# A change to a kernel

A Trainium2 kernel in raw Bass. Each change is traced through the code before it is run; then its result is given, and at the end why.

## The inputs

The reference program's inputs, by name, type and shape:

~~~text
L0_attn_x: float32 [4, 1024, 256]
L0_attn_c_attn_w: float32 [768, 256]
L0_attn_c_attn_b: float32 [768]
L0_attn_q2l_w: float32 [32, 16]
L0_attn_q2l_b: float32 [32]
L0_attn_kv2l_w: float32 [32, 16]
L0_attn_kv2l_b: float32 [32]
L0_attn_l2o_w: float32 [16, 32]
L0_attn_l2o_b: float32 [16]
L0_attn_wqk_w: float32 [32, 32]
L0_attn_wqk_b: float32 [32]
L0_attn_cproj_w: float32 [256, 256]
L0_attn_cproj_b: float32 [256]
L0_ffn_w_qkv: float32 [256, 768]
L0_ffn_w_o: float32 [256, 256]
L0_ffn_g1: float32 [256]
L0_ffn_b1: float32 [256]
L0_ffn_wg: float32 [256, 8]
L0_ffn_w1: float32 [8, 256, 1024]
L0_ffn_bb1: float32 [8, 1024]
L0_ffn_w2: float32 [8, 1024, 256]
L0_ffn_bb2: float32 [8, 256]
L0_ffn_g2: float32 [256]
L0_ffn_b2: float32 [256]
~~~

## The kernel

This version passes the check below. Parts that the changes do not touch are left out, as marked.

~~~python
from contextlib import ExitStack
import concourse.bass as bass
from concourse import mybir
import numpy as np
F32 = mybir.dt.float32
F32R = mybir.dt.float32r
BF16 = mybir.dt.bfloat16
FP16 = mybir.dt.float16
U32 = mybir.dt.uint32
ALU = mybir.AluOpType
ACT = mybir.ActivationFunctionType
AX = mybir.AxisListType
P = 128
B, T, C = 4, 1024, 256
H, HD, L = 16, 16, 32
NH = B * H
E, F = 8, 1024
CC = C // P
CH = 512
NT = CH // P
KB = T // P
TT = B * T // P
# ... lines 23 to 25 left out
PACKS = {
    "latent": dict(
# ... lines 28 to 35 left out
        wv=CC * C,
# ... lines 37 to 44 left out
    "block": dict(
# ... lines 46 to 51 left out
        before=P,
# ... lines 53 to 69 left out
def attention_constants(i):
# ... lines 71 to 88 left out
    return {
# ... lines 90 to 97 left out
        "wv": w[2 * C:].T.reshape(CC, P, C).transpose(1, 0, 2),
# ... lines 99 to 105 left out
def block_constants(i):
    chunks = lambda a: a.reshape(CC, P, -1).transpose(1, 0, 2)
    f = lambda n: i["L0_ffn_" + n]
    out = {
        "wqkv2": chunks(f("w_qkv")), "wo2": chunks(f("w_o")), "wg": chunks(f("wg")),
        "ident": np.eye(P, dtype=np.float32), "eps": np.full((P, 1), EPS, np.float32),
        "before": np.triu(np.ones((P, P), np.float32), 1), "ones": np.ones((P, P), np.float32),
# ... lines 113 to 118 left out
    return np.stack([np.cos(angle), np.sin(angle)], 1).astype(np.float32)
def over_chunks(eng, chunk):
    for half in range(2):
        chunk(0, half, half == 0)
# ... lines 123 to 128 stand in the diff
    def sbuf(self, name, shape, dt=F32):
        return self.ctx.enter_context(self.nc.sbuf_tensor(name, shape, dt))
    def psum(self, name, shape, dt=F32):
        return self.ctx.enter_context(self.nc.psum_tensor(name, shape, dt))
# ... lines 133 to 139 left out
def compose_weights(nc, t, packed, cst, rope_dram, rope, wlat, blat, wout, cout):
# ... lines 141 to 149 left out
    with nc.Block() as block:
# ... lines 151 to 156 left out
        def _(pe):
            pe.wait_ge(loaded, 48)
            step = 0
            for w in range(2):
                for g in range(2):
                    if step >= 2:
                        pe.wait_ge(moved, step - 1)
                    for cc in range(CC):
                        last = nc.tensor.matmul(ps[step % 2][:, cc * C:(cc + 1) * C], rows[w][:, g, cc * P:(cc + 1) * P],
                                                to_latent[w].rearrange("p e m -> p (e m)"), start=True, stop=True)
                    last.then_inc(made, 1)
                    step += 1
            pe.wait_ge(moved, step - 1)
# ... lines 170 to 174 left out
            step += 1
            for hg in range(4):
                pe.wait_ge(moved, step - 1)
                nc.tensor.matmul(ps[step % 2][:, 0:C], l2o[:, hg, :], cproj[:, hg // 2, :], start=True, stop=True).then_inc(made, 1)
                step += 1
            pe.wait_ge(moved, step)
            for g in range(2):
# ... lines 182 to 184 left out
                step += 1
            pe.wait_ge(moved, step - 1)
# ... lines 187 to 192 left out
        def _(dve):
            step = 0
            for w in range(2):
                for g in range(2):
                    dve.wait_ge(made, step + 1)
                    nc.vector.tensor_copy(wlat[:, :, w, :, g, :],
                                          ps[step % 2][:, :].rearrange("p (c e m) -> p c e m", c=CC, e=2)).then_inc(moved, 1)
                    step += 1
            dve.wait_ge(made, step + 1)
# ... lines 202 to 206 left out
            step += 1
            for hg in range(4):
                dve.wait_ge(made, step + 1)
                nc.vector.tensor_copy(t1[:, hg, :], ps[step % 2][:, 0:C]).then_inc(moved, 1)
                step += 1
            for g in range(2):
                dve.wait_ge(made, step + 1)
                nc.vector.tensor_copy(wout[:, g, :], ps[g][:, 0:C]).then_inc(moved, 1)
                step += 1
            dve.wait_ge(made, step + 1)
            nc.vector.tensor_tensor(cout[:, :], ps[0][:, 0:C], c("cproj_bias"), ALU.add).then_inc(moved, 1)
def latent_projections(nc, t, x, cst, rope, wlat, blat, qk, vs):
    ps_t = [t.psum(f"lp_t{n}", [P, CH]) for n in range(2)]
    ps_pair = [[t.psum(f"lp_pair{n}{e}", [P, CH]) for e in range(2)] for n in range(2)]
# ... lines 221 to 227 stand in the diff
    rstd = t.sbuf("lp_rstd", [P, NT])
    prod = t.sbuf("lp_prod", [P, 4, CH])
    rot = t.sbuf("lp_rot", [P, 2, 2, CH])
    out = t.sbuf("lp_out", [P, 4, 2, 2, CH], F32R)
# ... lines 232 to 234 left out
    xn_ready, turned, xT_ready = (t.sem("lp_" + n) for n in ("xn_ready", "turned", "xT_ready"))
    pair_ready, products, rot_ready, q_ready = (t.sem("lp_" + n) for n in ("pair_ready", "products", "rot_ready", "q_ready"))
    hi_ready, lo_ready, v_ready, v_used, zeroed = (t.sem("lp_" + n) for n in ("hi_ready", "lo_ready", "v_ready", "v_used", "zeroed"))
    out_left = [t.sem(f"lp_out_left{r}") for r in range(4)]
# ... lines 239 to 241 left out
    wv = const(cst, "wv").rearrange("p (c n) -> p c n", c=CC)
    bv = const(cst, "bv").rearrange("p (h d) -> p h d", h=H)
    xt = x.rearrange("b (s j p) c -> (b s) p j c", s=2, p=P)
    chunks = 2 * B
    with nc.Block() as block:
        @block.sync
        def _(sp):
            for half in range(2):
                sp.dma_start(xc[:, half], xt[half]).then_inc(x_in[half], 16)
            def chunk(b, half, more):
                ck = 2 * b + half
                if more:
                    sp.wait_ge(xn_ready, NT * (ck + 1))
                    sp.dma_start(xc[:, half], xt[bass.ds(ck + 2, 1)].rearrange("a p j c -> p (a j) c")).then_inc(x_in[half], 16)
                for r in range(4):
                    w, g = r // 2, r % 2
                    sp.wait_ge(lo_ready, 2 * (4 * ck + r + 1))
                    for hl in range(2):
                        for e in range(2):
                            dst = qk[w][hl][bass.ds(b * H + g * 8, 8), e * HD:(e + 1) * HD, half * CH:(half + 1) * CH]
                            sp.dma_start(dst, out[:, r, hl, e, :].bitcast(F32)).then_inc(out_left[r], 16)
                sp.wait_ge(v_used, NT * (ck + 1))
                for j in range(NT):
                    kb = half * NT + j
                    dst = vs[bass.ds(b * H, H), :, kb * 2 * HD:(kb + 1) * 2 * HD].rearrange("h p e -> p h e")
                    sp.dma_start(dst, vt[:, j]).then_inc(v_left, 16)
            with sp.Fori(0, B - 1) as b:
                for half in range(2):
                    chunk(b, half, True)
            for half in range(2):
                chunk(B - 1, half, False)
            for r in range(4):
                sp.wait_ge(out_left[r], 16 * 4 * chunks)
            sp.wait_ge(v_left, 16 * NT * chunks)
        @block.vector
# ... lines 277 to 283 stand in the diff
                    nc.vector.bn_stats(stats[:, j], xc[:, half, j, :]).then_inc(stats_done, 1)
                dve.wait_ge(stats_done, NT * (ck + 1))
                nc.vector.memset(std[:, :], 0.0)
                for j in range(NT):
                    nc.vector.bn_aggr(mv[:, j], stats[:, j]).then_inc(var_ready, 1)
                dve.wait_ge(std_ready, ck + 1)
                nc.vector.reciprocal(rstd[:, :], std[:, :]).then_inc(rstd_ready, 1)
                dve.wait_ge(rstd_ready, ck + 1)
                if not first:
                    dve.wait_ge(turned, CC * ck)
# ... lines 294 to 301 stand in the diff
                        nc.vector.scalar_tensor_tensor(out=prod[:, k], in0=ps_pair[r % 2][e][:, :], scalar=blat[:, w, e, g:g + 1],
                                                       in1=table, op0=ALU.add, op1=ALU.mult).then_inc(products, 1)
                    dve.wait_ge(products, 4 * (n + 1))
                    nc.vector.tensor_tensor(rot[:, r % 2, 0], prod[:, 0], prod[:, 1], ALU.subtract).then_inc(rot_ready, 1)
                    nc.vector.tensor_tensor(rot[:, r % 2, 1], prod[:, 2], prod[:, 3], ALU.add).then_inc(rot_ready, 1)
                    dve.wait_ge(hi_ready, 2 * (n + 1))
# ... lines 308 to 316 left out
                    dve.wait_ge(zeroed, 2)
                else:
                    dve.wait_ge(v_left, 16 * NT * ck)
                for j in range(NT):
# ... lines 321 to 340 stand in the diff
                        act.wait_ge(rot_ready, 2 * (n + 1))
                    if not first:
                        act.wait_ge(out_left[r], 64 * ck)
                    for e in range(2):
                        if w == 0:
                            ins = nc.scalar.activation(out[:, r, 0, e, :], ps_q[e][:, :], ACT.Identity, bias=wqk_bias[:, e:e + 1])
# ... lines 347 to 364 stand in the diff
                    if not (first and r < 2):
# ... lines 366 to 372 stand in the diff
                    n = 4 * ck + r
                    pe.wait_ge(rot_ready, 2 * (n + 1))
                    if r == 1:
                        pe.wait_ge(lo_ready, 2 * n)
                    elif not first:
                        pe.wait_ge(lo_ready, 2 * (n - 2))
                    for o in range(2):
                        for e in range(2):
                            last = nc.tensor.matmul(ps_q[o][:, :], wqk[:, o, e, :], rot[:, r % 2, e], start=(e == 0), stop=(e == 1))
                    last.then_inc(q_ready, 1)
                pair(0)
                pair(1)
# ... lines 385 to 398 stand in the diff
    ps_p = [t.psum(f"mi_p{n}", [P, CH]) for n in range(4)]
    oc = t.sbuf("mi_o", [P, 2, NT, C])
    xc = t.sbuf("mi_x", [P, 2, NT, C])
    oT = t.sbuf("mi_oT", [P, CC, CH])
    nT = t.sbuf("mi_nT", [P, CC, CH])
# ... lines 404 to 411 left out
    out = t.sbuf("mi_out", [P, 4, 2, CH], F32R)
    vt = t.sbuf("mi_v", [P, NT, H, 2 * HD])
    names = ("turned", "oT_ready", "y_ready", "y_used", "nT_ready", "n_turned", "p_ready", "hi_ready", "lo_ready", "v_ready", "v_used",
             "yn_ready", "x1_ready", "n1_ready", "zeroed")
    turned, oT_ready, y_ready, y_used, nT_ready, n_turned, p_ready, hi_ready, lo_ready, v_ready, v_used, yn_ready, x1_ready, \
# ... lines 417 to 419 left out
    out_left = [t.sem(f"mi_out_left{r}") for r in range(4)]
# ... lines 421 to 427 left out
    chunks = 2 * B
    HG = H // 4
    with nc.Block() as block:
        @block.sync
        def _(sp):
# ... lines 433 to 439 left out
            def chunk(b, half, more):
                ck = 2 * b + half
                sp.wait_ge(x1_ready, ck + 1)
                if more:
                    load(b + 1, half)
                sp.dma_start(x1t[bass.ds(ck, 1)].rearrange("a p j c -> p (a j) c"), x1c[:, :, :]).then_inc(x1_left, 16)
                sp.wait_ge(n1_ready, NT * (ck + 1))
                sp.dma_start(n1t[bass.ds(ck, 1)].rearrange("a p j c -> p (a j) c"), n1c[:, :, :]).then_inc(n1_left, 16)
                for r in range(4):
                    w, g = r // 2, r % 2
                    sp.wait_ge(lo_ready, 4 * ck + r + 1)
                    for hl in range(2):
                        dst = qk[w][hl][bass.ds(b * H + g * 8, 8), 0:HD, half * CH:(half + 1) * CH]
                        sp.dma_start(dst, out[:, r, hl, :].bitcast(F32)).then_inc(out_left[r], 16)
                sp.wait_ge(v_used, 2 * (ck + 1))
                for j in range(NT):
                    kb = half * NT + j
                    dst = vs[bass.ds(b * H, H), :, kb * 2 * HD:(kb + 1) * 2 * HD].rearrange("h p e -> p h e")
                    sp.dma_start(dst, vt[:, j]).then_inc(v_left, 16)
            with sp.Fori(0, B - 1) as b:
                for half in range(2):
                    chunk(b, half, True)
            for half in range(2):
                chunk(B - 1, half, False)
            for r in range(4):
                sp.wait_ge(out_left[r], 16 * 2 * chunks)
# ... lines 466 to 469 left out
        def _(dve):
            nc.vector.memset(vt[:, :, :, HD + 1:], 0.0).then_inc(zeroed, 1)
            nc.vector.memset(vt[:, :, :, HD:HD + 1], 1.0).then_inc(zeroed, 1)
            def norm(ck, k, src, dst, ready):
# ... lines 474 to 478 left out
                    nc.vector.bn_aggr(mv[:, k, j], stats[:, k, j]).then_inc(var_ready[k], 1)
                dve.wait_ge(std_ready[k], ck + 1)
                nc.vector.reciprocal(rstd[:, k, :], std[:, k, :]).then_inc(rstd_ready[k], 1)
# ... lines 482 to 488 stand in the diff
                    nc.vector.tensor_tensor(y[:, 2 * k:2 * k + 2], ps_y[k][:, :].rearrange("p (j n) -> p j n", j=2),
                                            cout[:, :].unsqueeze(1).to_broadcast([P, 2, C]), ALU.add).then_inc(y_used, 1)
                dve.wait_ge(y_used, 2 * (ck + 1))
                norm(ck, 0, y, yn, yn_ready)
                dve.wait_ge(yn_ready, NT * (ck + 1))
                dve.wait_ge(x_in[half], 16 * (b + 1))
                if not first:
                    dve.wait_ge(x1_left, 16 * ck)
                nc.vector.tensor_tensor(x1c[:, :, :], xc[:, half], yn[:, :, :], ALU.add).then_inc(x1_ready, 1)
                dve.wait_ge(x1_ready, ck + 1)
# ... lines 499 to 504 stand in the diff
                    nc.vector.tensor_tensor(out[:, r, 1, :], ps_p[r][:, :], out[:, r, 0, :].bitcast(F32), ALU.subtract).then_inc(lo_ready, 1)
                if first:
                    dve.wait_ge(zeroed, 2)
                else:
                    dve.wait_ge(v_left, 16 * NT * ck)
                for k in range(2):
# ... lines 511 to 539 stand in the diff
                for cc in range(CC):
# ... lines 541 to 578 stand in the diff
    ps_l = t.psum("af_l", [P, NT, E])
    oc = t.sbuf("af_o", [P, 2, NT, C])
    nc1 = t.sbuf("af_n", [P, 2, NT, C])
    oT = t.sbuf("af_oT", [P, CC, CH])
    hT = t.sbuf("af_hT", [P, CC, CH])
# ... lines 584 to 591 left out
    names = ("turned", "oT_ready", "y_ready", "y_used", "stats_done", "var_ready", "std_ready", "rstd_ready", "yn_ready", "yg_ready",
             "h_ready", "h_turned", "hT_ready", "l_ready", "l_used")
    turned, oT_ready, y_ready, y_used, stats_done, var_ready, std_ready, rstd_ready, yn_ready, yg_ready, h_ready, h_turned, hT_ready, \
# ... lines 595 to 603 left out
    with nc.Block() as block:
        @block.sync
        def _(sp):
# ... lines 607 to 613 left out
            def chunk(b, half, more):
                ck = 2 * b + half
                sp.wait_ge(h_ready, ck + 1)
                if more:
                    load(b + 1, half)
                sp.dma_start(ht[bass.ds(ck, 1)].rearrange("a p j c -> p (a j) c"), hc[:, half]).then_inc(h_left[half], 16)
            with sp.Fori(0, B - 1) as b:
                for half in range(2):
                    chunk(b, half, True)
            for half in range(2):
                chunk(B - 1, half, False)
# ... lines 625 to 631 stand in the diff
                    dve.wait_ge(y_ready, 2 * ck + k + 1)
                    nc.vector.tensor_tensor(y[:, 2 * k:2 * k + 2], ps_y[k][:, :].rearrange("p (j n) -> p j n", j=2),
                                            nc1[:, half, 2 * k:2 * k + 2], ALU.add).then_inc(y_used, 1)
                dve.wait_ge(y_used, 2 * (ck + 1))
                for j in range(NT):
                    nc.vector.bn_stats(stats[:, j], y[:, j, :]).then_inc(stats_done, 1)
                dve.wait_ge(stats_done, NT * (ck + 1))
                nc.vector.memset(std[:, :], 0.0)
                for j in range(NT):
                    nc.vector.bn_aggr(mv[:, j], stats[:, j]).then_inc(var_ready, 1)
                dve.wait_ge(std_ready, ck + 1)
                nc.vector.reciprocal(rstd[:, :], std[:, :]).then_inc(rstd_ready, 1)
                dve.wait_ge(rstd_ready, ck + 1)
                for j in range(NT):
                    nc.vector.tensor_scalar(yn[:, j], y[:, j], mv[:, j, 0:1], rstd[:, j:j + 1], ALU.subtract, ALU.mult).then_inc(yn_ready, 1)
# ... lines 647 to 678 stand in the diff
                    last.then_inc(turned, 1)
                pe.wait_ge(oT_ready, CC * (ck + 1))
                if not first:
                    pe.wait_ge(y_used, 2 * ck)
                for j in range(NT):
                    for cc in range(CC):
                        last = nc.tensor.matmul(ps_y[j // 2][:, (j % 2) * C:(j % 2 + 1) * C], oT[:, cc, j * P:(j + 1) * P], wo[:, cc, :],
# ... lines 686 to 691 stand in the diff
                        last = nc.tensor.transpose(ps_t[cc][:, j * P:(j + 1) * P], hc[:, half, j, cc * P:(cc + 1) * P], ident)
                    last.then_inc(h_turned, 1)
                pe.wait_ge(hT_ready, CC * (ck + 1))
                if not first:
                    pe.wait_ge(l_used, ck)
                for j in range(NT):
# ... lines 698 to 704 stand in the diff
    index = t.sbuf("ro_index", [P, TT, 8], U32)
    chosen = t.sbuf("ro_chosen", [P, TT, 2])
    onehot = t.sbuf("ro_onehot", [P, TT, 2, E])
    count = t.sbuf("ro_count", [P, TT, E])
# ... lines 709 to 723 left out
    step, gap_ready, egap_ready, counted, ranked, zeroed, filled = (
        t.sem("ro_" + n) for n in ("step", "gap_ready", "egap_ready", "counted", "ranked", "zeroed", "filled"))
    with nc.Block() as block:
# ... lines 727 to 740 left out
        def _(pe):
            pe.wait_ge(counted, 1)
            flat = count[:, :, :].rearrange("p t e -> p (t e)")
            nc.tensor.matmul(ps[:, 0].rearrange("p t e -> p (t e)"), const(cst, "before"), flat, start=True, stop=True)
            nc.tensor.matmul(ps[:, 1].rearrange("p t e -> p (t e)"), const(cst, "ones"), flat, start=True, stop=True).then_inc(ranked, 1)
        @block.vector
        def _(dve):
            done = 0
            def link(ins):
                nonlocal done
                done += 1
                ins.then_inc(step, 1)
                dve.wait_ge(step, done)
# ... lines 754 to 800 left out
def scatter_rows(nc, t, h, place, xs):
# ... lines 802 to 805 left out
    with nc.Block() as block:
        @block.sync
        def _(sp):
            for n in range(RINGS):
                sp.dma_start(rows[n][:, :], ht[n]).then_inc(h_in[n], 16)
            with sp.Fori(1, TT // RINGS) as k:
# ... lines 812 to 823 left out
def split_expert_weights(nc, t, w1, w2, w1s, w2s, bb_dram, bb):
# ... lines 825 to 830 left out
    with nc.Block() as block:
        @block.sync
        def _(sp):
            for dst, src_bb in zip(bb, bb_dram):
                sp.dma_start(dst[:, :, :], src_bb).then_inc(bb_in, 16)
# ... lines 836 to 842 left out
        def _(act):
            for e in range(E):
                for w, pair in enumerate((w1s, w2s)):
                    act.wait_ge(w_in[w][e % 2], 16 * (e // 2 + 1))
                    nc.scalar.copy(pair[0][:, e].rearrange("p a b -> p (a b)"), stage[w][e % 2][:, :]).then_inc(hi, 1)
        @block.vector
        def _(dve):
            for e in range(E):
                for w, pair in enumerate((w1s, w2s)):
                    dve.wait_ge(hi, 2 * e + w + 1)
                    nc.vector.tensor_tensor(pair[1][:, e].rearrange("p a b -> p (a b)"), stage[w][e % 2][:, :],
                                            pair[0][:, e].rearrange("p a b -> p (a b)"), ALU.subtract).then_inc(lo, 1)
def experts(nc, t, cst, xs, ys, tile_expert, bb, w1s, w2s):
# ... lines 856 to 870 left out
    turned, xh_ready, xl_ready, h_ready, gelu_ready, ah_ready, al_ready, y_ready, y_used = (
        t.sem("ex_" + n) for n in ("turned", "xh_ready", "xl_ready", "h_ready", "gelu_ready", "ah_ready", "al_ready", "y_ready", "y_used"))
# ... lines 873 to 876 left out
    def over_pairs(eng, step):
        for par in range(2):
            step(0, par, par == 0)
        with eng.Fori(1, PAIRS) as k:
            for par in range(2):
                step(k, par, False)
    def expert_of(eng, tile):
        return eng.value_load(tile_expert[0:1, bass.ds(tile, 1)] if not isinstance(tile, int) else tile_expert[0:1, tile:tile + 1],
                              min_val=0, max_val=E - 1)
    with nc.Block() as block:
        @block.sync
        def _(sp):
            for par in range(2):
                sp.dma_start(xc[:, par], xst[par]).then_inc(x_in[par], 16)
            def load(k, par):
                sp.wait_ge(turned, 2 * k + par + 1)
                sp.dma_start(xc[:, par], row(xst[bass.ds(2 * (k + 1) + par, 1)])).then_inc(x_in[par], 16)
            def store(k, par):
                sp.wait_ge(y_used, 2 * k + par + 1)
# ... lines 896 to 898 left out
            with sp.Fori(1, PAIRS - 1) as k:
# ... lines 900 to 908 left out
        def _(pe):
            def turn(k, par, first):
# ... lines 911 to 916 left out
                last.then_inc(turned, 1)
# ... lines 918 to 932 left out
            def second_product(k, par, first):
                i = 2 * k + par
                e = expert_of(pe, i)
                if not first:
                    pe.wait_ge(y_used, i - 1)
# ... lines 938 to 955 left out
            with pe.Fori(1, PAIRS - 1) as k:
# ... lines 957 to 966 left out
        def _(act):
            def step(k, par, first):
                i = 2 * k + par
                act.wait_ge(turned, i + 1)
                if not (isinstance(k, int) and k == 0):
                    act.wait_ge(h_ready, 2 * (i - 1))
                nc.scalar.copy(xh[:, par], ps_x[:, :, :]).then_inc(xh_ready, 1)
# ... lines 974 to 984 left out
            step(0, 0, True)
            step(0, 1, True)
            gelu(0, 0, True)
            step(1, 0, False)
            gelu(0, 1, True)
            step(1, 1, False)
            with act.Fori(1, PAIRS - 1) as k:
                gelu(k, 0, False)
                step(k + 1, 0, False)
                gelu(k, 1, False)
                step(k + 1, 1, False)
# ... lines 996 to 998 left out
        def _(dve):
# ... lines 1000 to 1013 left out
            def add_bias(k, par, first):
# ... lines 1015 to 1019 left out
                nc.vector.tensor_tensor(yc[:, par], ps_y[par][:, :], bb2[:, bass.ds(e, 1), :].rearrange("p a n -> p (a n)"),
                                        ALU.add).then_inc(y_used, 1)
# ... lines 1022 to 1030 left out
            with dve.Fori(1, PAIRS - 1) as k:
# ... lines 1032 to 1040 left out
def combine(nc, t, cst, weight, place, ys, h, x1, out):
# ... lines 1042 to 1056 left out
    part_ready, sum_ready, n_ready, gained_ready, v_ready, vn_ready, ready = (
        t.sem("co_" + n) for n in ("part_ready", "sum_ready", "n_ready", "gained_ready", "v_ready", "vn_ready", "ready"))
# ... lines 1059 to 1063 left out
    chunks = 2 * B
    with nc.Block() as block:
# ... lines 1066 to 1075 left out
        def _(sp):
# ... lines 1077 to 1079 left out
            def chunk(b, half, more):
                ck = 2 * b + half
                sp.wait_ge(ready, ck + 1)
                sp.dma_start(one(tiles(out)[bass.ds(ck, 1)]), result[:, half]).then_inc(left[half], 16)
                if more:
                    load(b + 1, half)
            for half in range(2):
                load(0, half)
            with sp.Fori(0, B - 1) as b:
                for half in range(2):
                    chunk(b, half, True)
            for half in range(2):
                chunk(B - 1, half, False)
            for half in range(2):
                sp.wait_ge(left[half], 16 * B)
        @block.scalar
        def _(act):
            def chunk(b, half, first):
                for k in range(2):
                    act.wait_ge(var_ready[k], NT * (2 * b + half + 1))
                    nc.scalar.activation(std[:, k, :], mv[:, k, :, 1], ACT.Sqrt, bias=eps).then_inc(std_ready[k], 1)
            over_chunks(act, chunk)
        @block.vector
        def _(dve):
            def norm(ck, k, src, dst, ready):
# ... lines 1105 to 1113 left out
                for j in range(NT):
                    nc.vector.tensor_scalar(dst[:, j], src[:, j], mv[:, k, j, 0:1], rstd[:, k, j:j + 1], ALU.subtract, ALU.mult).then_inc(ready, 1)
            def chunk(b, half, first):
                ck = 2 * b + half
                dve.wait_ge(h_in[half], 16 * (b + 1))
                dve.wait_ge(y_in[half], 16 * 2 * NT * (b + 1))
                share = lambda j, e: weight[:, bass.ds(ck * NT + j, 1), e]
                for j in range(NT):
                    nc.vector.scalar_tensor_tensor(out=part[:, j], in0=y[:, half, j, 0], scalar=share(j, 0), in1=hc[:, half, j],
                                                   op0=ALU.mult, op1=ALU.add).then_inc(part_ready, 1)
                dve.wait_ge(part_ready, NT * (ck + 1))
                for j in range(NT):
                    nc.vector.scalar_tensor_tensor(out=s[:, j], in0=y[:, half, j, 1], scalar=share(j, 1), in1=part[:, j],
                                                   op0=ALU.mult, op1=ALU.add).then_inc(sum_ready, 1)
                dve.wait_ge(sum_ready, NT * (ck + 1))
                norm(ck, 0, s, norm1, n_ready)
                dve.wait_ge(n_ready, NT * (ck + 1))
                nc.vector.tensor_tensor(gained[:, :, :], norm1[:, :, :], over_tiles(const(cst, "g2")), ALU.mult).then_inc(gained_ready, 1)
                dve.wait_ge(gained_ready, ck + 1)
                nc.vector.tensor_tensor(v[:, :, :], gained[:, :, :], over_tiles(const(cst, "b2")), ALU.add).then_inc(v_ready, 1)
                dve.wait_ge(v_ready, ck + 1)
                norm(ck, 1, v, vn, vn_ready)
                dve.wait_ge(vn_ready, NT * (ck + 1))
                dve.wait_ge(x_in[half], 16 * (b + 1))
                if not isinstance(b, int):
                    dve.wait_ge(left[half], 16 * b)
                nc.vector.tensor_tensor(result[:, half], xc[:, half], vn[:, :, :], ALU.add).then_inc(ready, 1)
            over_chunks(dve, chunk)
# ... lines 1142 to 1147 left out
def attention(nc, t, name, cst, masks, qk, vs, part_rows, scale, os):
# ... lines 1149 to 1158 left out
    oT = t.sbuf(f"{name}_oT", [P, 2, 512])
# ... lines 1160 to 1166 left out
    zeroed, s_ready, s_reduced, st_ready, p_ready, pv_done = (
        t.sem(f"{name}_" + n) for n in ("zeroed", "s_ready", "s_reduced", "st_ready", "p_ready", "pv_done"))
    joined, high, split_ready, mT_ready, mrow_ready = (
        t.sem(f"{name}_" + n) for n in ("joined", "high", "split_ready", "mT_ready", "mrow_ready"))
    oT_ready, o_turned, recip_ready, o_ready = (t.sem(f"{name}_" + n) for n in ("oT_ready", "o_turned", "recip_ready", "o_ready"))
    LOADS = 16 * 7
    groups = NH // 4
    def over_groups(eng, body):
        body(0, True, False)
        with eng.Fori(1, groups - 1) as g:
            body(g, False, False)
        body(groups - 1, False, True)
    with nc.Block() as block:
# ... lines 1180 to 1227 left out
        def _(dve):
# ... lines 1229 to 1232 left out
            def join(m, parity):
# ... lines 1234 to 1237 left out
                nc.vector.tensor_copy(split[:, parity, 0], maxima[:, parity, 0:KB]).then_inc(high, 1)
                dve.wait_ge(high, m + 1)
# ... lines 1240 to 1275 left out
            with dve.Fori(2, groups - 1) as g:
# ... lines 1277 to 1280 left out
        def _(act):
            def take_output(g, qc, first):
# ... lines 1283 to 1285 left out
                nc.scalar.copy(oT[:, qc, :], ps_o[qc][:, :]).then_inc(oT_ready, 1)
            def body(g, first, last):
                for h in range(4):
                    n = 4 * g + h
                    for u in range(UNITS):
# ... lines 1291 to 1295 left out
                        nc.scalar.activation(prob[:, u % 3, 0:width], ps_st[u % 2][:, 0:width], ACT.Exp, scale=scale).then_inc(p_ready, 1)
# ... lines 1297 to 1304 left out
            with act.Fori(2, groups) as g:
# ... lines 1306 to 1308 left out
        def _(pe):
# ... lines 1310 to 1319 left out
            def column_scores(n, u, slot, first):
                qc, j, q0 = COLUMNS[u]
                width = 512 * (qc + 1) - q0
                if not first:
                    pe.wait_ge(p_ready, UNITS * n + u - 1)
# ... lines 1325 to 1329 left out
            def value_product(n, u, h):
                qc, j, q0 = COLUMNS[u]
                width = 512 * (qc + 1) - q0
                pe.wait_ge(p_ready, UNITS * n + u + 1)
# ... lines 1334 to 1338 left out
            def turn_output(g, qc):
                pe.wait_ge(oT_ready, 2 * g + qc + 1)
                for q in range(4):
                    last = nc.tensor.transpose(ps_m[:, q * P:(q + 1) * P], oT[:, qc, q * P:(q + 1) * P], ident)
# ... lines 1343 to 1348 left out
            def body(g, first, last):
                for h in range(4):
                    n = 4 * g + h
                    for u in range(UNITS):
# ... lines 1353 to 1359 left out
                        if u >= LAG:
                            if h == 0 and not first and u == LAG:
                                pe.wait_ge(oT_ready, 2 * g - 1)
                            if h == 0 and not first and u == LAG + 4:
                                pe.wait_ge(oT_ready, 2 * g)
# ... lines 1365 to 1388 left out
def build(nc, a, outs):
    internal = lambda name, shape, dt=F32: nc.dram_tensor(name, shape, dt, kind="Internal").ap()
    qk = [[internal(f"{w}_{hl}", [NH, 2 * HD, T]) for hl in ("high", "low")] for w in "qk"]
    vs = internal("v_rows", [NH, P, KB * 2 * HD])
    os = internal("attended", [NH // 4 * 2, P, 4, 4 * HD])
    x1, n1, h = (internal(n, [B, T, C]) for n in ("x1", "n1", "h_rows"))
    xs, ys = (internal(n, [TILES * P, C]) for n in ("sorted_rows", "expert_rows"))
    sems = []
    with ExitStack() as whole:
# ... lines 1398 to 1415 left out
        with ExitStack() as ctx:
# ... lines 1417 to 1419 left out
            wlat = t.sbuf("w_latent", [P, CC, 2, 2, 2, P])
            blat = t.sbuf("b_latent", [P, 2, 2, 2])
            with ExitStack() as inner:
                compose_weights(nc, Tools(nc, inner, sems), {which: a[which] for which in PACKS}, cst, a["rope"], rope, wlat, blat, wout, cout)
            with ExitStack() as inner:
                latent_projections(nc, Tools(nc, inner, sems), a["x"], cst, rope, wlat, blat, qk, vs)
# ... lines 1426 to 1454 left out
def kernel(**inputs):
# ... lines 1456 to 1470 left out
    out = nc.dram_tensor("out_dram", (B, T, C), F32, kind="ExternalOutput").ap()
# ... lines 1472 to 1474 left out
~~~

## The check

Each version is built for the chip and then run in the instruction-level simulator with its race detector on. The run must end, and the outputs must be finite and agree with the reference within bounds. A version can fail by a data race, a semaphore race, a deadlock, NaN or inf, wrong values, a read of memory that it has not written, or a refusal by the build. The simulator fills memory that was never written with NaN and refuses most reads of bytes that still belong to an earlier tile.

## Change 1, to the kernel above

~~~diff
--- before.py
+++ after.py
@@ -123,6 +123,20 @@
     with eng.Fori(1, B) as b:
         for half in range(2):
             chunk(b, half, False)
+def over_chunks_ahead(eng, begin, finish):
+    def ahead(b, half):
+        begin(b, half, False)
+        return True
+    begin(0, 0, True)
+    finish(0, 0, True, lambda: ahead(0, 1))
+    finish(0, 1, False, lambda: ahead(1, 0))
+    with eng.Fori(1, B - 1) as b:
+        finish(b, 0, False, lambda: ahead(b, 1))
+        finish(b, 1, False, lambda: ahead(b + 1, 0))
+    finish(B - 1, 0, False, lambda: ahead(B - 1, 1))
+    finish(B - 1, 1, False, lambda: False)
+def beyond_first_batch(b):
+    return not isinstance(b, int) or b > 0
 class Tools:
     def __init__(self, nc, ctx, sems):
         self.nc, self.ctx, self.sems = nc, ctx, sems
@@ -221,7 +235,7 @@
     ps_q = [t.psum(f"lp_q{e}", [P, CH]) for e in range(2)]
     xc = t.sbuf("lp_x", [P, 2, NT, C])
     xn = t.sbuf("lp_xn", [P, NT, C])
-    xT = t.sbuf("lp_xT", [P, CC, CH])
+    xT = t.sbuf("lp_xT", [P, 2, CC, CH])
     stats = t.sbuf("lp_stats", [P, NT, 6])
     mv = t.sbuf("lp_mv", [P, NT, 2])
     std = t.sbuf("lp_std", [P, NT])
@@ -277,7 +291,7 @@
         def _(dve):
             nc.vector.memset(vt[:, :, :, HD + 1:], 0.0).then_inc(zeroed, 1)
             nc.vector.memset(vt[:, :, :, HD:HD + 1], 1.0).then_inc(zeroed, 1)
-            def chunk(b, half, first):
+            def begin(b, half, first):
                 ck = 2 * b + half
                 dve.wait_ge(x_in[half], 16 * b + 16)
                 for j in range(NT):
@@ -294,8 +308,12 @@
                 for j in range(NT):
                     nc.vector.tensor_scalar(xn[:, j], xc[:, half, j, :], mv[:, j, 0:1], rstd[:, j:j + 1],
                                             ALU.subtract, ALU.mult).then_inc(xn_ready, 1)
+            def finish(b, half, first, ahead):
+                ck = 2 * b + half
                 for r in range(4):
                     w, g, n = r // 2, r % 2, 4 * ck + r
+                    if r == 2:
+                        ahead()
                     dve.wait_ge(pair_ready, n + 1)
                     cos, sin = (rope[:, k, half * CH:(half + 1) * CH] for k in range(2))
                     for k, (e, table) in enumerate(((0, cos), (1, sin), (1, cos), (0, sin))):
@@ -321,20 +339,24 @@
                     dve.wait_ge(v_ready, 2 * ck + j // 2 + 1)
                     nc.vector.tensor_tensor(vt[:, j, :, 0:HD], ps_t[j // 2][:, (j % 2) * C:(j % 2 + 1) * C].rearrange("p (h d) -> p h d", h=H),
                                             bv, ALU.add).then_inc(v_used, 1)
-            over_chunks(dve, chunk)
+            over_chunks_ahead(dve, begin, finish)
         @block.scalar
         def _(act):
-            def chunk(b, half, first):
+            def begin(b, half, first):
                 ck = 2 * b + half
                 act.wait_ge(var_ready, NT * (ck + 1))
                 nc.scalar.activation(std[:, :], mv[:, :, 1], ACT.Sqrt, bias=eps).then_inc(std_ready, 1)
-                if not first:
-                    act.wait_ge(v_ready, 2 * ck)
+                if beyond_first_batch(b):
+                    act.wait_ge(v_ready, 2 * (ck - 1))
                 for cc in range(CC):
                     act.wait_ge(turned, CC * ck + cc + 1)
-                    nc.scalar.copy(xT[:, cc, :], ps_t[cc][:, :]).then_inc(xT_ready, 1)
+                    nc.scalar.copy(xT[:, half, cc, :], ps_t[cc][:, :]).then_inc(xT_ready, 1)
+            def finish(b, half, first, ahead):
+                ck = 2 * b + half
                 for r in range(4):
                     w, n = r // 2, 4 * ck + r
+                    if r == 2:
+                        ahead()
                     if w == 0:
                         act.wait_ge(q_ready, 2 * ck + r + 1)
                     else:
@@ -347,18 +369,20 @@
                         else:
                             ins = nc.scalar.copy(out[:, r, 0, e, :], rot[:, r % 2, e])
                         ins.then_inc(hi_ready, 1)
-            over_chunks(act, chunk)
+            over_chunks_ahead(act, begin, finish)
         @block.tensor
         def _(pe):
-            def chunk(b, half, first):
+            def begin(b, half, first):
                 ck = 2 * b + half
                 pe.wait_ge(xn_ready, NT * (ck + 1))
-                if not first:
-                    pe.wait_ge(v_used, NT * ck)
+                if beyond_first_batch(b):
+                    pe.wait_ge(v_used, NT * (ck - 1))
                 for cc in range(CC):
                     for j in range(NT):
                         last = nc.tensor.transpose(ps_t[cc][:, j * P:(j + 1) * P], xn[:, j, cc * P:(cc + 1) * P], ident)
                     last.then_inc(turned, 1)
+            def finish(b, half, first, ahead):
+                ck = 2 * b + half
                 pe.wait_ge(xT_ready, CC * (ck + 1))
                 def pair(r):
                     w, g, n = r // 2, r % 2, 4 * ck + r
@@ -366,7 +390,7 @@
                         pe.wait_ge(products, 4 * (n - 1))
                     for e in range(2):
                         for cc in range(CC):
-                            last = nc.tensor.matmul(ps_pair[r % 2][e][:, :], wlat[:, cc, w, e, g, :], xT[:, cc, :],
+                            last = nc.tensor.matmul(ps_pair[r % 2][e][:, :], wlat[:, cc, w, e, g, :], xT[:, half, cc, :],
                                                     start=(cc == 0), stop=(cc == CC - 1))
                     last.then_inc(pair_ready, 1)
                 def apply_wqk(r):
@@ -385,14 +409,19 @@
                 apply_wqk(0)
                 pair(2)
                 apply_wqk(1)
-                pair(3)
+                if ahead():
+                    pair(3)
+                    pe.wait_ge(xT_ready, CC * (ck + 2))
+                else:
+                    pair(3)
+                    pe.wait_ge(v_used, NT * ck)
                 for j in range(NT):
                     for cc in range(CC):
-                        last = nc.tensor.matmul(ps_t[j // 2][:, (j % 2) * C:(j % 2 + 1) * C], xT[:, cc, j * P:(j + 1) * P], wv[:, cc, :],
+                        last = nc.tensor.matmul(ps_t[j // 2][:, (j % 2) * C:(j % 2 + 1) * C], xT[:, half, cc, j * P:(j + 1) * P], wv[:, cc, :],
                                                 start=(cc == 0), stop=(cc == CC - 1))
                     if j % 2:
                         last.then_inc(v_ready, 1)
-            over_chunks(pe, chunk)
+            over_chunks_ahead(pe, begin, finish)
 def between_attentions(nc, t, x, os, cst, wout, cout, x1, n1, qk, vs):
     ps_t = [t.psum(f"mi_t{n}", [P, CH]) for n in range(2)]
     ps_y = [t.psum(f"mi_y{n}", [P, CH]) for n in range(2)]
@@ -482,7 +511,7 @@
                 dve.wait_ge(rstd_ready[k], ck + 1)
                 for j in range(NT):
                     nc.vector.tensor_scalar(dst[:, j], src[:, j], mv[:, k, j, 0:1], rstd[:, k, j:j + 1], ALU.subtract, ALU.mult).then_inc(ready, 1)
-            def chunk(b, half, first):
+            def begin(b, half, first):
                 ck = 2 * b + half
                 for k in range(2):
                     dve.wait_ge(y_ready, 2 * ck + k + 1)
@@ -499,6 +528,9 @@
                 if not first:
                     dve.wait_ge(n1_left, 16 * ck)
                 norm(ck, 1, x1c, n1c, n1_ready)
+            def finish(b, half, first, ahead):
+                ck = 2 * b + half
+                ahead()
                 for r in range(4):
                     n = 4 * ck + r
                     dve.wait_ge(hi_ready, n + 1)
@@ -511,29 +543,39 @@
                     dve.wait_ge(v_ready, 2 * ck + k + 1)
                     nc.vector.tensor_copy(vt[:, 2 * k:2 * k + 2, :, 0:HD],
                                           ps_y[k][:, :].rearrange("p (j h d) -> p j h d", j=2, h=H)).then_inc(v_used, 1)
-            over_chunks(dve, chunk)
+            over_chunks_ahead(dve, begin, finish)
         @block.scalar
         def _(act):
             def deviation(ck, k):
                 act.wait_ge(var_ready[k], NT * (ck + 1))
                 nc.scalar.activation(std[:, k, :], mv[:, k, :, 1], ACT.Sqrt, bias=eps).then_inc(std_ready[k], 1)
-            def chunk(b, half, first):
-                ck = 2 * b + half
+            def take_transposed(ck, src_turned, dst, done):
                 for cc in range(CC):
-                    act.wait_ge(turned, CC * ck + cc + 1)
-                    nc.scalar.copy(oT[:, cc, :], ps_t[cc][:, :]).then_inc(oT_ready, 1)
+                    act.wait_ge(src_turned, CC * ck + cc + 1)
+                    nc.scalar.copy(dst[:, cc, :], ps_t[cc][:, :]).then_inc(done, 1)
+            def high(ck, r, first):
+                act.wait_ge(p_ready, 4 * ck + r + 1)
+                if not first:
+                    act.wait_ge(out_left[r], 32 * ck)
+                nc.scalar.copy(out[:, r, 0, :], ps_p[r][:, :]).then_inc(hi_ready, 1)
+            def begin(ck, before):
+                take_transposed(ck, turned, oT, oT_ready)
                 deviation(ck, 0)
+                for r in range(2):
+                    before(r)
                 deviation(ck, 1)
-                for cc in range(CC):
-                    act.wait_ge(n_turned, CC * ck + cc + 1)
-                    nc.scalar.copy(nT[:, cc, :], ps_t[cc][:, :]).then_inc(nT_ready, 1)
-                for r in range(4):
-                    n = 4 * ck + r
-                    act.wait_ge(p_ready, n + 1)
-                    if not first:
-                        act.wait_ge(out_left[r], 32 * ck)
-                    nc.scalar.copy(out[:, r, 0, :], ps_p[r][:, :]).then_inc(hi_ready, 1)
-            over_chunks(act, chunk)
+                for r in range(2, 4):
+                    before(r)
+                take_transposed(ck, n_turned, nT, nT_ready)
+            begin(0, lambda r: None)
+            begin(1, lambda r: high(0, r, True))
+            begin(2, lambda r: high(1, r, False))
+            with act.Fori(1, B - 1) as b:
+                for half in range(2):
+                    begin(2 * b + half + 1, lambda r: high(2 * b + half, r, False))
+            begin(2 * B - 1, lambda r: high(2 * B - 2, r, False))
+            for r in range(4):
+                high(2 * B - 1, r, False)
         @block.tensor
         def _(pe):
             def turn(src, done):
@@ -541,38 +583,49 @@
                     for j in range(NT):
                         last = nc.tensor.transpose(ps_t[cc][:, j * P:(j + 1) * P], src[:, j, cc * P:(cc + 1) * P], ident)
                     last.then_inc(done, 1)
-            def chunk(b, half, first):
+            def begin(b, half, first):
                 ck = 2 * b + half
                 pe.wait_ge(o_in[half], 16 * HG * (b + 1))
                 if not first:
                     pe.wait_ge(nT_ready, CC * ck)
                 turn(oc[:, half], turned)
                 pe.wait_ge(oT_ready, CC * (ck + 1))
-                if not first:
-                    pe.wait_ge(v_used, 2 * ck)
+                if beyond_first_batch(b):
+                    pe.wait_ge(v_used, 2 * (ck - 1))
                 for j in range(NT):
                     for cc in range(CC):
                         last = nc.tensor.matmul(ps_y[j // 2][:, (j % 2) * C:(j % 2 + 1) * C], oT[:, cc, j * P:(j + 1) * P], wout[:, cc, :],
                                                 start=(cc == 0), stop=(cc == CC - 1))
                     if j % 2:
                         last.then_inc(y_ready, 1)
+            def turn_n1(ck):
                 pe.wait_ge(n1_ready, NT * (ck + 1))
                 turn(n1c, n_turned)
+            def finish(b, half, first, ahead):
+                ck = 2 * b + half
+                if first:
+                    turn_n1(0)
                 pe.wait_ge(nT_ready, CC * (ck + 1))
+                more = ahead()
                 for r in range(4):
                     if not first:
                         pe.wait_ge(lo_ready, 4 * (ck - 1) + r + 1)
                     for cc in range(CC):
                         last = nc.tensor.matmul(ps_p[r][:, :], wqkv[:, cc, r * P:(r + 1) * P], nT[:, cc, :], start=(cc == 0), stop=(cc == CC - 1))
                     last.then_inc(p_ready, 1)
-                pe.wait_ge(y_used, 2 * (ck + 1))
+                if more:
+                    pe.wait_ge(y_used, 2 * (ck + 2))
+                else:
+                    pe.wait_ge(v_used, 2 * ck)
                 for j in range(NT):
                     for cc in range(CC):
                         last = nc.tensor.matmul(ps_y[j // 2][:, (j % 2) * C:(j % 2 + 1) * C], nT[:, cc, j * P:(j + 1) * P], wqkv[:, cc, 2 * C:],
                                                 start=(cc == 0), stop=(cc == CC - 1))
                     if j % 2:
                         last.then_inc(v_ready, 1)
-            over_chunks(pe, chunk)
+                if more:
+                    turn_n1(ck + 1)
+            over_chunks_ahead(pe, begin, finish)
 def after_attentions(nc, t, n1, os, cst, h, logits):
     ps_t = [t.psum(f"af_t{n}", [P, CH]) for n in range(2)]
     ps_y = [t.psum(f"af_y{n}", [P, CH]) for n in range(2)]
@@ -625,7 +678,7 @@
                 sp.wait_ge(h_left[half], 16 * B)
         @block.vector
         def _(dve):
-            def chunk(b, half, first):
+            def begin(b, half, first):
                 ck = 2 * b + half
                 dve.wait_ge(n_in[half], 16 * (b + 1))
                 for k in range(2):
@@ -647,32 +700,41 @@
                 dve.wait_ge(yn_ready, NT * (ck + 1))
                 nc.vector.tensor_tensor(yg[:, :, :], yn[:, :, :], over_tiles(const(cst, "g1")), ALU.mult).then_inc(yg_ready, 1)
                 dve.wait_ge(yg_ready, ck + 1)
-                if not isinstance(b, int):
+                if beyond_first_batch(b):
                     dve.wait_ge(h_left[half], 16 * b)
                 nc.vector.tensor_tensor(hc[:, half], yg[:, :, :], over_tiles(const(cst, "b1")), ALU.add).then_inc(h_ready, 1)
+            def finish(b, half, first, ahead):
+                ck = 2 * b + half
+                ahead()
                 dve.wait_ge(l_ready, ck + 1)
                 nc.vector.tensor_copy(logits[:, bass.ds(ck * NT, NT), :], ps_l[:, :, :]).then_inc(l_used, 1)
-            over_chunks(dve, chunk)
+            over_chunks_ahead(dve, begin, finish)
         @block.scalar
         def _(act):
-            def chunk(b, half, first):
-                ck = 2 * b + half
+            def take_transposed(ck, src_turned, dst, done):
                 for cc in range(CC):
-                    act.wait_ge(turned, CC * ck + cc + 1)
-                    nc.scalar.copy(oT[:, cc, :], ps_t[cc][:, :]).then_inc(oT_ready, 1)
+                    act.wait_ge(src_turned, CC * ck + cc + 1)
+                    nc.scalar.copy(dst[:, cc, :], ps_t[cc][:, :]).then_inc(done, 1)
+            def deviation(ck):
                 act.wait_ge(var_ready, NT * (ck + 1))
                 nc.scalar.activation(std[:, :], mv[:, :, 1], ACT.Sqrt, bias=eps).then_inc(std_ready, 1)
-                for cc in range(CC):
-                    act.wait_ge(h_turned, CC * ck + cc + 1)
-                    nc.scalar.copy(hT[:, cc, :], ps_t[cc][:, :]).then_inc(hT_ready, 1)
-            over_chunks(act, chunk)
+            def step(ck):
+                take_transposed(ck + 1, turned, oT, oT_ready)
+                take_transposed(ck, h_turned, hT, hT_ready)
+                deviation(ck + 1)
+            take_transposed(0, turned, oT, oT_ready)
+            deviation(0)
+            step(0)
+            with act.Fori(1, 2 * B - 1) as ck:
+                step(ck)
+            take_transposed(2 * B - 1, h_turned, hT, hT_ready)
         @block.tensor
         def _(pe):
-            def chunk(b, half, first):
+            def begin(b, half, first):
                 ck = 2 * b + half
                 pe.wait_ge(o_in[half], 16 * HG * (b + 1))
-                if not first:
-                    pe.wait_ge(hT_ready, CC * ck)
+                if beyond_first_batch(b):
+                    pe.wait_ge(hT_ready, CC * (ck - 1))
                 for cc in range(CC):
                     for j in range(NT):
                         last = nc.tensor.transpose(ps_t[cc][:, j * P:(j + 1) * P], oc[:, half, j, cc * P:(cc + 1) * P], ident)
@@ -686,6 +748,9 @@
                                                 start=(cc == 0), stop=(cc == CC - 1))
                     if j % 2:
                         last.then_inc(y_ready, 1)
+            def finish(b, half, first, ahead):
+                ck = 2 * b + half
+                ahead()
                 pe.wait_ge(h_ready, ck + 1)
                 for cc in range(CC):
                     for j in range(NT):
@@ -698,7 +763,7 @@
                     for cc in range(CC):
                         last = nc.tensor.matmul(ps_l[:, j, :], hT[:, cc, j * P:(j + 1) * P], wg[:, cc, :], start=(cc == 0), stop=(cc == CC - 1))
                 last.then_inc(l_ready, 1)
-            over_chunks(pe, chunk)
+            over_chunks_ahead(pe, begin, finish)
 def route(nc, t, cst, logits, weight, place, tile_expert, xs):
     ps = t.psum("ro_ps", [P, 2, TT, E])
     top = t.sbuf("ro_top", [P, TT, 8])
~~~

### Trace

1. Hunks in order.
 - New `over_chunks_ahead` (begin of the next chunk runs inside finish of the current one) and `beyond_first_batch`.
 - `latent_projections`: `lp_xT` gains a `half` axis; DVE, ACT and PE are split into begin and finish. Semaphores `v_ready`, `v_used`, `turned`, `xT_ready`; banks `ps_t`.
 - `between_attentions`: DVE and PE are split, ACT gets `take_transposed`, `high` and `begin(ck, before)`. Buffers `oT`, `nT`, `n1c`, `out`; banks `ps_t`, `ps_y`, `ps_p`.
 - `after_attentions`: the same split, ACT as `step(ck)`. Buffers `hc`, `hT`, `oT`; banks `ps_t`, `ps_y`, `ps_l`.

2. Trip counts, B=4. The driver begins 0, 1, 2, then for b=1..2 begins 2b+1 and 2b+2 (3 to 6), then 7. Finish runs 0 to 7. The middle ACT runs `begin` 0, 1, 2, 3..6, 7 and `high` 0, 1, 2..5, 6, 7. The last ACT runs `step(0)`, `step(1..6)`, then `h_turned` of 7. All engines cover eight chunks. In the loop `b + 1` is not an int, so `beyond_first_batch` is true; it is also true for the plain `begin(1, 0, ...)`. No lambda outlives its trip.

3. Space: `lp_xT` goes from 4 KiB to 8 KiB per partition. Its large neighbours (`lp_out` 32 KiB, and 4 to 8 KiB each for others) are far from 208 KiB. PSUM tiles are unchanged.

4. Latent, PE on `ps_t`. Order: T0 (transposes), pairs, T1, `pair(3)`, V0, then T2, V1, and so on. Could T1 overwrite T0 before ACT copied it? `pe.wait_ge(xT_ready, CC * (ck + 1))` opens finish 0 with value 2, so no. V0 over T1: `pe.wait_ge(xT_ready, CC * (ck + 2))`, value 4, covers both copies. T2 over V0: `v_used, NT * (ck - 1)` is 4, all of V0's adds. Middle, T5 over V3: 16, four chunks of four. Last, V7 over V6: the else branch waits for 28, seven chunks; T7 was copied before finish 7 by `xT_ready` 16.

5. Latent, `xT`. ACT writes half 0 for chunk 2; the last reader of chunk 0 there is V0. `act.wait_ge(v_ready, 2 * (ck - 1))` is 2, and V0 increments twice. The pair matmuls precede V0, and matmuls complete in program order according to the Trainium skill's TensorE page. Chunk 1 writes fresh half 1. Every matmul reads its own `half`.

6. Latent, deadlock? In finish 0, DVE at r=2 runs begin 1 and waits `std_ready` 2. ACT supplies that after r=0 and r=1, which need `q_ready` 2. PE issues `apply_wqk(1)` before `ahead()`, with `rot_ready` 4 and `lo_ready` 2 both from DVE's r=0 and r=1. So ACT reaches Sqrt, DVE produces `xn_ready` 8, and PE does T1 and `pair(3)`, the latter needing products 8. DVE's r=2 needs `pair_ready` 3, issued before begin 1. V0 needs only ACT's copies, which precede ACT's r=2. The loop is not closed. A later trip: T2 needs `v_used` 4 from DVE's finish 0; ACT r=1 of chunk 1 needs `out_left[1]` 64, from SP's chunk 0. The load for chunk 2 was issued at SP's `xn_ready` 4, before its store waits.

7. Latent, DVE's begin overwrites `xn`: `turned, CC * ck` is 2 for chunk 1, after T0. `std` of chunk 0 was released by `std_ready` 1 and the reciprocal. `xc[half]` is reloaded only after `xn_ready`.

8. Middle, PE order: T0, Y0, N0 (turn of `n1c`), T1, Y1, P0, V0, N1, T2, Y2, P1, V1, N2. `ps_t`: N0 follows `oT_ready` 2, T1 follows `nT_ready` 2, N1 follows `oT_ready` 4, T2 follows `nT_ready` 4. `ps_y`: Y1 over Y0 has no direct wait, which looks missing; however N0 waited `n1_ready` 4, and DVE raises that only after `y_used` 2. V0 over Y1 waits `y_used` 4; Y2 over V0 waits `v_used` 2. Last, V7 over V6: `v_used` 14, two per seven chunks.

9. Middle, single buffers. DVE's begin 1 rewrites `n1c` while N0 may read it? It first needs `y_ready` 3, from Y1, which PE issues after N0 and completes after it. The store is held by `n1_left` 16. `nT` of chunk 1 is written after `n_turned` 3, from N1, behind P0 and V0. `oT` of chunk 1 is written after `turned` 3, behind Y0. `ps_p` in P1 waits `lo_ready` r+1, and lo follows hi, so neither reader remains.

10. Middle, cycles. DVE begin 1 needs `std_ready[1]` 2; ACT sends it after `high(0,0)` and `high(0,1)`, needing `p_ready` 2. P0 is issued after Y1, which needs only ACT's `oT` copies. V0 needs `y_used` 4, early in begin 1; N1 then needs `n1_ready` 8, which DVE reaches. For chunk 2, `high(1,0)` needs `out_left[0]` 32: SP's chunk 0 follows lo of chunk 0, done in DVE's finish 0 before begin 2. DVE's `x1_left` 32 comes from SP's chunk 1 store, which follows SP's `v_used` 2, also from finish 0. The body of `load` is left out; it is called after `x1_ready`, when `oc` and `xc` of that half have been read.

11. Last phase, PE order: T0, Y0, T1, Y1, H0, L0, T2, Y2, H1, L1. H0 over T1 follows `oT_ready` 4; T2 over H0 waits `hT_ready, CC * (ck - 1)` = 2; T1 over T0 follows `oT_ready` 2. Y1 over Y0 waits `y_used` 2. ACT's order T1, H0, deviation 1 matches PE; H0 needs only `h_ready` 1 from begin 0, so deviation 1 is reached and begin 1 ends.

12. Last phase, `hc`. DVE's begin 2 overwrites half 0, read by H0 and by the store. DVE passed `l_ready` 1 in finish 0, after H0; `h_left[0]` 16 holds the store. The former test `not isinstance(b, int)` would have missed integer b=1; the new helper catches it. `hT` for chunk 1 follows `h_turned` 3, issued after L0. `ps_l` keeps its `l_used` wait. `yg` is reread only behind ACT's deviation, itself behind `h_turned` of the previous chunk, hence behind `h_ready`.

13. Each semaphore here keeps a single incrementing engine or DMA slot, and waits remain cumulative counts, so no second increment can satisfy them. New operands are the same matmul, copy and activation forms.

14. No fault was found. The riskiest access is Y1 into `ps_y` over Y0 without its own wait; `pe.wait_ge(n1_ready, NT * (ck + 1))` in `turn_n1(0)` closes it. Next is V0 over T1 in `ps_t`, closed by `xT_ready, CC * (ck + 2)`. The version is expected to pass; the residual risk lies in the lines left out.

Verdict before the run: it passes the check (chance of passing: 90 in 100).

### Result

The version passed the check.

## Why change 1 passed

A near version failed with a data race:

~~~text
PsumBankConflict: PSUM bank conflict (core 0): PE WRITE(mi_y0) and the earlier DVE READ(mi_y0) both use PSUM bank 2, partitions 0-31, and nothing orders them: the earlier instruction is DVE instruction #1796 and engine PE is only synchronized with DVE instructions through #1795.
Prior Instruction I-5167 : DVE TensorCopy wait:S[mi_v_ready]>=13 out=[dt.float32@mi_v_set:[[2048, 128], [32, 32], [1, 16]]] in=[dt.float32@mi_y0_set:[[512, 128], [1, 512]]]  update:S[mi_v_used]++1
[cut]
~~~

From that version to this one:

~~~diff
--- before.py
+++ after.py
@@ -415,4 +415,5 @@
                 else:
                     pair(3)
+                    pe.wait_ge(v_used, NT * ck)
                 for j in range(NT):
                     for cc in range(CC):
@@ -613,5 +614,8 @@
                         last = nc.tensor.matmul(ps_p[r][:, :], wqkv[:, cc, r * P:(r + 1) * P], nT[:, cc, :], start=(cc == 0), stop=(cc == CC - 1))
                     last.then_inc(p_ready, 1)
-                pe.wait_ge(y_used, 2 * (ck + (2 if more else 1)))
+                if more:
+                    pe.wait_ge(y_used, 2 * (ck + 2))
+                else:
+                    pe.wait_ge(v_used, 2 * ck)
                 for j in range(NT):
                     for cc in range(CC):
~~~

The easiest place to break was the last chunk of `between_attentions`, where PE writes the value product of chunk 7 into `ps_y` over that of chunk 6. In earlier chunks the next Y product comes between two value products, and the `v_used` wait in `begin` comes before that Y product. Chunk 7 has no next begin, so only the else branch protects it: `pe.wait_ge(v_used, 2 * ck)`, that is 14, both copies of seven chunks.

The near version waited there for `y_used` 2 * (7 + 1) = 16. DVE reaches that inside `ahead()`, before the lo subtractions and V copies of chunk 6. PE's other DVE wait in finish 7, `lo_ready`, ends at 28, the last subtraction just before those copies. The message names this pair: the DVE TensorCopy that waits for `mi_v_ready` >= 13 = 2 * 6 + 0 + 1 is copy k=0 of chunk 6, reading `mi_y0`, and PE is synchronized only through the instruction before it, likely that subtraction.

The rule comes from the message and the Trainium skill's PSUM page: two engines on one bank and quadrant must be ordered. That page also says such a collision returns wrong data on the chip; not run there.

The trace in hindsight. The forecast was right. Step 8 decided it: "V7 over V6: `v_used` 14" is the wait whose absence the message reports, and 2 * 7 = 14 holds. The near version also lacked the latent wait of step 4, but the message does not concern it: there `pair(2)` of chunk 7 already waits for `products` 4 * 29 = 116, which DVE reaches only after its adds of chunk 6. Recounted: latent `v_used` 28 = 4 * 7, `xT_ready` 16 = 2 * 8, `out_left` 64 and 32, `hT_ready` 2, and begins 0 to 7. Step 14 ranked Y1 over Y0 as the riskiest access; the `n1_ready` 4 it names does order that pair, while the near failure was the V7 case of step 8. The pass settles the cycle doubts of steps 6 and 10 in the simulator. Step 10 rested on the unprinted body of `load`, and step 6 on the unprinted `lo_ready` increments.

To carry over. When work of the next chunk is moved ahead inside the current one, list for the last chunk the previous user of each PSUM bank, and check that the wait counts that user's reads rather than an earlier stage already satisfied.
